# A change to a kernel

A Trainium2 kernel in Tile. Each change is traced through the code before it is run; then its result is given, and at the end why.

## The inputs

The reference program's inputs, by name, type and shape:

~~~text
L0_attn_a_x: float32 [4, 1024, 256]
L0_attn_a_W_dq: float32 [128, 256]
L0_attn_a_W_uq: float32 [256, 128]
L0_attn_a_W_dkv: float32 [128, 256]
L0_attn_a_W_uk: float32 [256, 128]
L0_attn_a_W_uv: float32 [256, 128]
L0_attn_a_W_o: float32 [256, 256]
L0_attn_b_conv_w: float32 [256, 4]
L0_attn_b_Wq: float32 [256, 128]
L0_attn_b_Wk: float32 [256, 128]
L0_attn_b_Wv: float32 [256, 256]
L0_attn_b_Wb: float32 [256, 4]
L0_attn_b_Wg: float32 [256, 256]
L0_attn_b_norm_w: float32 [64]
L0_attn_b_Wo: float32 [256, 256]
L0_ffn_wf: float32 [256, 256]
L0_ffn_uf: float32 [256, 256]
L0_ffn_bf: float32 [256]
L0_ffn_wi: float32 [256, 256]
L0_ffn_ui: float32 [256, 256]
L0_ffn_bi: float32 [256]
L0_ffn_wc: float32 [256, 256]
L0_ffn_uc: float32 [256, 256]
L0_ffn_bc: float32 [256]
L0_ffn_wo: float32 [256, 256]
L0_ffn_uo: float32 [256, 256]
L0_ffn_bo: float32 [256]
L0_ffn_in_c: float32 [256]
~~~

## The kernel

This version passes the check below. Parts that the changes do not touch are left out, as marked.

~~~python
import math
from contextlib import ExitStack
import concourse.bass as bass
import concourse.tile as tile
from concourse import mybir
from concourse.bass import ds
from concourse.masks import make_identity
from concourse._compat import with_exitstack
F32 = mybir.dt.float32
BF16 = mybir.dt.bfloat16
AF = mybir.ActivationFunctionType
ALU = mybir.AluOpType
AX = mybir.AxisListType
PSUM = bass.MemoryType.PSUM
P = 128
B, T, C = 4, 1024, 256
KC = C // P
NBP = B // 2
CH = 64
NCH = T // CH
EPS = 1e-5
NEG = -1e30
NH, HS = 16, 16
QL = KVL = 128
H, DK, DV = 4, 32, 64
# ... lines 26 to 45 stand in the diff
                nc.vector.tensor_scalar(
                    xn, x[:, g0 + i, :], mv[:, i, 0:1], rs[:, i : i + 1], ALU.subtract, ALU.mult
                )
                for kc in range(KC):
                    o = ps[:, kc, ci, :]
                    if off is not None:
                        o = ps[:, kc].rearrange("p b (c t) -> p b c t", c=2)[:, :, ci, :]
                    nc.tensor.transpose(o, xn[:, ds(kc * P, P)], k.ident)
            if off is None:
                nc.scalar.copy(dst[:, :, c : c + 2, :], ps)
            else:
                nc.scalar.copy(dst[:, :, :, ds(off + c * CH, 2 * CH)], ps)
# ... lines 58 to 69 stand in the diff
                eng = nc.sync if q == 0 else nc.scalar
                eng.dma_start(
                    out=xa[:, b, ds(4 * q, 4), :],
                    in_=x[b, ds(q * 512, 512), :].rearrange("(n p) d -> p n d", p=P),
                )
        wdqT = wp.tile([P, KC, QL], F32, name="wdqT")
# ... lines 76 to 86 stand in the diff
            wuk = pp.tile([P, KC, KVL], F32, name="wuk")
            wuv = pp.tile([P, KC, KVL], F32, name="wuv")
            woT = pp.tile([P, KC, C], F32, name="woT")
            nc.scalar.dma_start(out=wdq, in_=w["W_dq"])
            for t, n in ((wuq, "W_uq"), (wuk, "W_uk"), (wuv, "W_uv"), (woT, "W_oT")):
                nc.scalar.dma_start(out=t, in_=w[n].rearrange("(k p) m -> p k m", p=P))
            mf = pp.tile([P, P], F32, name="mf")
# ... lines 94 to 248 stand in the diff
        big = es.enter_context(tc.tile_pool(name="f_big", bufs=2))
        sm = es.enter_context(tc.tile_pool(name="f_sm", bufs=3))
        pps = es.enter_context(tc.tile_pool(name="f_ps", bufs=8, space=PSUM))
        xnT = []
        for bp in range(NBP):
            t = big.tile([P, KC, NCH, P], F32, tag="xnT", name="xnT")
            layer_norm_T(k, sm, pps, k.X[:, bp], 0, NCH, t)
            xnT.append(t)
        cur = big.tile([P, KC, T], F32, tag="c", name="c")
        for m in range(KC):
            nc.vector.tensor_copy(cur[:, m, :], f["in_c"][:, m : m + 1].broadcast_to([P, T]))
        cdup = big.tile([P, KC, NCH, 2, CH], F32, tag="cdup", name="cdup", bufs=1)
        for t in range(B):
            x = xnT[t // 2].rearrange("p k c (b t) -> p k c b t", b=2)[:, :, :, t % 2, :]
            last = t == B - 1
            new = None if last else big.tile([P, KC, T], F32, tag="c", name="c")
            for n in range(T // 512):
                cols, chunks = ds(n * 512, 512), ds(n * 8, 8)
                for m in range(KC):
                    act = []
                    for gate, fn in (("f", AF.Sigmoid), ("i", AF.Sigmoid), ("c", AF.Tanh)):
                        ps = pps.tile([P, 512], F32, tag="ps1", name="ps_gate")
                        for kc in range(KC):
                            nc.tensor.matmul(
                                ps, f["w" + gate][:, kc, ds(m * P, P)], x[:, kc, chunks, :],
                                start=kc == 0, stop=False,
                            )
                        for kc in range(KC):
                            nc.tensor.matmul(
                                ps, f["u" + gate][:, kc, ds(m * P, P)], cur[:, kc, cols],
                                start=False, stop=kc == KC - 1,
                            )
                        a = sm.tile([P, 512], F32, tag="g" + gate, name="gate")
                        nc.scalar.activation(a, ps, fn, bias=f["b" + gate][:, m : m + 1])
                        act.append(a)
                    nc.gpsimd.tensor_tensor(act[1], act[1], act[2], ALU.mult)
                    nc.vector.tensor_tensor(act[0], act[0], cur[:, m, cols], ALU.mult)
                    if last:
                        cd = cdup[:, m, chunks]
                        nc.vector.tensor_tensor(
                            cd[:, :, 0, :], act[0].rearrange("p (c t) -> p c t", t=CH),
                            act[1].rearrange("p (c t) -> p c t", t=CH), ALU.add,
                        )
                        nc.gpsimd.tensor_copy(cd[:, :, 1, :], cd[:, :, 0, :])
                    else:
                        nc.vector.tensor_tensor(new[:, m, cols], act[0], act[1], ALU.add)
            cur = new
        for c in range(NCH):
            ps = pps.tile([P, C], F32, tag="ps1", name="ps_e")
            for kc in range(KC):
                nc.tensor.matmul(ps, cdup[:, kc, c], f["uo"][:, kc, :], start=kc == 0, stop=kc == KC - 1)
            e = sm.tile([P, C], F32, tag="e", name="e")
            nc.vector.tensor_tensor(e, ps, f["bo"], ALU.add)
            for bp in range(NBP):
                ps = pps.tile([P, C], F32, tag="ps1", name="ps_h")
                for kc in range(KC):
                    nc.tensor.matmul(
                        ps, xnT[bp][:, kc, c], f["wo"][:, kc, :], start=kc == 0, stop=kc == KC - 1
                    )
                h = sm.tile([P, C], F32, tag="h", name="h")
                nc.vector.tensor_tensor(h, ps, e, ALU.add)
                nc.scalar.activation(h, h, AF.Tanh)
                xs = k.X[:, bp, c, :]
                nc.gpsimd.tensor_tensor(xs, xs, h, ALU.add)
            if out is not None and c % 4 == 3:
                store(k, out, c // 4)
def store(k, out, q):
    for bp in range(NBP):
        for b2 in range(2):
            k.nc.sync.dma_start(
                out=out[2 * bp + b2, ds(q * 4 * CH, 4 * CH), :].rearrange("(c t) d -> t c d", t=CH),
                in_=k.X[ds(b2 * CH, CH), bp, ds(4 * q, 4), :],
            )
def delta_net(k, w):
    nc, tc = k.nc, k.tc
    with ExitStack() as es:
        wp = es.enter_context(tc.tile_pool(name="d_w", bufs=1))
        big = es.enter_context(tc.tile_pool(name="d_big", bufs=1))
        sm = es.enter_context(tc.tile_pool(name="d_sm", bufs=2))
        kp = es.enter_context(tc.tile_pool(name="d_keep", bufs=3))
        pps = es.enter_context(tc.tile_pool(name="d_ps", bufs=6, space=PSUM))
        pst = es.enter_context(tc.tile_pool(name="d_state", bufs=1, space=PSUM))
        wa = wp.tile([P, KC, 512], F32, name="wa")
        wb = wp.tile([P, KC, C + H], F32, name="wb")
        wo = wp.tile([P, KC, C], F32, name="wo")
        cw = wp.tile([P, KC, 4], F32, name="cw")
        normw = wp.tile([P, DV], F32, name="normw")
        for dst, n in (
            (wa[:, :, 0:P], "Wq"), (wa[:, :, P : 2 * P], "Wk"), (wa[:, :, 2 * P :], "Wv"),
            (wb[:, :, 0:C], "Wg"), (wb[:, :, C:], "Wb"), (wo, "Wo"), (cw, "conv_w"),
        ):
            nc.sync.dma_start(out=dst, in_=w[n].rearrange("(k p) m -> p k m", p=P))
        nc.sync.dma_start(out=normw, in_=w["norm_w"].partition_broadcast(P))
        def select(ap, pattern, mul, base, op=ALU.is_ge, fill=0.0):
            nc.gpsimd.affine_select(
                out=ap, in_=ap, pattern=pattern, compare_op=op, fill=fill, base=base,
                channel_multiplier=mul,
            )
        m3 = wp.tile([P, 3, P], F32, name="m3")
# ... lines 348 to 351 left out
        nc.gpsimd.memset(m3[CH:P, 0, 0:CH], 0.0)
        nc.gpsimd.memset(m3[0:CH, 1:3, CH:P], 0.0)
        m2 = wp.tile([P, 2, P], F32, name="m2")
        nc.gpsimd.memset(m2, 0.0)
        select(m2[:, 0, :], [[-1, P]], 1, -1, ALU.not_equal, -1.0)
        select(m2[:, 1, :], [[1, P]], -1, -1, ALU.not_equal, -1.0)
# ... lines 358 to 361 left out
        for n in LEVELS:
            t = wp.tile([P, 2, CH], F32, name=f"ml{n}")
            nc.gpsimd.memset(t, 1.0)
            nb = CH // n
# ... lines 366 to 370 left out
        mbd = wp.tile([P, C], F32, name="mbd")
        nc.gpsimd.memset(mbd, 0.0)
        for h in range(H):
            nc.gpsimd.memset(mbd[ds(DK * h, DK), ds(DV * h, DV)], 1.0)
        zero = wp.tile([P, 512], F32, name="zero")
        nc.gpsimd.memset(zero, 0.0)
        ex = [wp.tile([P, 3, H, P], F32, name=f"ex{i}") for i in range(2)]
        for t in ex:
            nc.gpsimd.memset(t, 0.0)
        kx = [wp.tile([P, 2, P], F32, name=f"kx{i}") for i in range(4)]
# ... lines 381 to 383 left out
        for bp in range(NBP):
            t = pst.tile([P, 2, C], F32, name=f"st{bp}")
            nc.tensor.matmul(
                t.rearrange("p b d -> p (b d)"), zero[:, 0:P], zero, start=True, stop=True,
                skip_group_check=True,
            )
            st.append(t)
            sbd.append(wp.tile([P, 2, C], F32, name=f"sbd{bp}"))
        hist, hT = [], []
        for bp in range(NBP):
            t = wp.tile([P, KC, 2, 3], F32, name=f"hist{bp}")
            nc.gpsimd.memset(t, 0.0)
            hist.append(t)
            hT.append(big.tile([P, KC, NCH, 2, CH], F32, name=f"hT{bp}"))
        BL = 256
        def conv(bp, blk):
            xp = sm.tile([P, KC, 2, 3 + BL], F32, tag="xp", name="xp")
            nc.gpsimd.tensor_copy(xp[:, :, :, 0:3], hist[bp])
            layer_norm_T(k, sm, pps, k.X[:, bp], blk * BL // CH, (blk + 1) * BL // CH, xp, 3 - blk * BL)
            nc.gpsimd.tensor_copy(hist[bp], xp[:, :, :, BL:])
            for kc in range(KC):
                h = sm.tile([P, 2, BL], F32, tag="ch", name="ch")
                for i in range(4):
                    xs = xp[:, kc, :, ds(i, BL)]
                    if i == 0:
                        nc.vector.tensor_scalar(h, xs, cw[:, kc, 0:1], None, ALU.mult)
                    else:
                        nc.vector.scalar_tensor_tensor(
                            h, xs, cw[:, kc, i : i + 1], h, ALU.mult, ALU.add
                        )
                sg = sm.tile([P, 2, BL], F32, tag="csg", name="csg")
                nc.scalar.activation(sg, h, AF.Sigmoid)
                nc.gpsimd.tensor_tensor(
                    hT[bp][:, kc, ds(blk * BL // CH, BL // CH)].rearrange("p c b t -> p b c t"),
                    h.rearrange("p b (c t) -> p b c t", t=CH),
                    sg.rearrange("p b (c t) -> p b c t", t=CH), ALU.mult,
                )
        n_tile = 0
        def prepare(bp, c, r):
# ... lines 423 to 426 left out
            pa = pps.tile([P, 512], F32, tag="ps1", name="ps_qkv")
            for kc in range(KC):
                nc.tensor.matmul(pa, hT[bp][:, kc, c], wa[:, kc, :], start=kc == 0, stop=kc == KC - 1)
            pg = pps.tile([P, C + H], F32, tag="ps1", name="ps_gb")
            for kc in range(KC):
                nc.tensor.matmul(pg, hT[bp][:, kc, c], wb[:, kc, :], start=kc == 0, stop=kc == KC - 1)
            yield
            sg = sm.tile([P, C + H], F32, tag="sg", name="sg")
            nc.scalar.activation(sg, pg, AF.Sigmoid)
            beta = sg[:, C:]
            r.gs = kp.tile([P, H, DV], F32, tag="gs", name="gs")
            nc.vector.tensor_tensor(r.gs.rearrange("p h d -> p (h d)"), pg[:, 0:C], sg[:, 0:C], ALU.mult)
            nc.gpsimd.tensor_tensor(
                r.gs, r.gs, normw.unsqueeze(1).broadcast_to([P, H, DV]), ALU.mult
            )
            sq = sm.tile([P, 2 * H, DK], F32, tag="sq", name="sq")
            nc.scalar.activation(sq.rearrange("p h d -> p (h d)"), pa[:, 0 : 2 * P], AF.Square)
            rn = sm.tile([P, 2 * H], F32, tag="rn", name="rn")
            nc.vector.tensor_reduce(rn, sq, AX.X, ALU.add)
            nc.gpsimd.tensor_scalar(rn, rn, 1e-24, None, ALU.max)
            nc.gpsimd.tensor_tensor(rn, rn, k.mhalf, ALU.pow)
            qk = sm.tile([P, 3 * H, DK], F32, tag="qk", name="qk")
            nc.vector.tensor_tensor(
                qk[:, 0 : 2 * H, :], pa[:, 0 : 2 * P].rearrange("p (h d) -> p h d", d=DK),
                rn.unsqueeze(2).broadcast_to([P, 2 * H, DK]), ALU.mult,
            )
            kn = qk[:, H : 2 * H, :]
            nc.gpsimd.tensor_tensor(
                qk[:, 2 * H :, :], kn, beta.unsqueeze(2).broadcast_to([P, H, DK]), ALU.mult
            )
            for b2 in range(2):
                rows = ds(b2 * CH, CH)
                nc.gpsimd.tensor_copy(
                    kxt[rows, b2, :].rearrange("p (h d) -> p h d", d=DK), qk[rows, H : 2 * H, :]
                )
            r.vb = kp.tile([P, H, DV], F32, tag="vb", name="vb")
            nc.vector.tensor_tensor(
                r.vb, pa[:, 2 * P :].rearrange("p (h d) -> p h d", d=DV),
                beta.unsqueeze(2).broadcast_to([P, H, DV]), ALU.mult,
            )
            yield
            pt = pps.tile([P, 3, P], F32, tag="ps1", name="ps_qkT")
            for i in range(3):
                nc.tensor.transpose(pt[:, i, :], qk[:, ds(i * H, H), :], k.ident)
            r.qkT = kp.tile([P, 3, P], F32, tag="qkT", name="qkT")
            nc.scalar.copy(r.qkT, pt)
            for h in range(H):
                rows = ds(DK * h, DK)
                if h % 2:
                    nc.scalar.copy(e[rows, :, h, :], pt[rows, :, :])
                else:
                    nc.vector.tensor_copy(e[rows, :, h, :], pt[rows, :, :])
            yield
            aat = sm.tile([P, 2, H, P], F32, tag="aat", name="aat")
            r.pm = kp.tile([P, H, P], F32, tag="pm", name="pm")
            for i, (l, x, dst) in enumerate(((2, 1, aat[:, 0]), (1, 2, aat[:, 1]), (1, 0, r.pm))):
                ps = pps.tile([P, H, P], F32, tag="ps1", name="ps_a")
# ... lines 484 to 487 left out
                nc.vector.tensor_tensor(
                    dst, ps, m3[:, i, :].unsqueeze(1).broadcast_to([P, H, P]), ALU.mult
# ... lines 490 to 492 left out
            for s in range(2):
                nc.gpsimd.tensor_tensor(
                    t[:, s], aat[:, s], m2[:, s, :].unsqueeze(1).broadcast_to([P, H, P]), ALU.mult
                )
                nc.gpsimd.tensor_tensor(
                    t[:, s], t[:, s], k.ident.unsqueeze(1).broadcast_to([P, H, P]), ALU.add
                )
            for n in LEVELS:
                yield
# ... lines 502 to 504 left out
                py = pps.tile([P, 2, H, CH], F32, tag="ps1", name="ps_yz")
# ... lines 506 to 508 left out
                yz = sm.tile([P, 2, H, CH], F32, tag="yz", name="yz")
                nc.vector.tensor_tensor(
                    yz[:, s0:], py[:, s0:],
                    ml[n][:, s0:, :].unsqueeze(2).broadcast_to([P, len(sides), H, CH]), ALU.mult,
                )
                yield
                pw = pps.tile([P, 2, H, CH], F32, tag="ps1", name="ps_w")
# ... lines 516 to 522 left out
        def step(bp, c, r):
            first, last = c == 0, c == NCH - 1
            if first:
                z = r.vb.rearrange("p h d -> p (h d)")
            else:
                pz = pps.tile([P, C], F32, tag="ps1", name="ps_z")
                for b2 in range(2):
                    nc.tensor.matmul(
                        pz[ds(b2 * CH, CH), :], r.qkT[:, 2, ds(b2 * CH, CH)], sbd[bp][:, b2, :],
                        start=True, stop=True,
                    )
                z = sm.tile([P, C], F32, tag="z", name="z")
                nc.vector.tensor_tensor(z, r.vb.rearrange("p h d -> p (h d)"), pz, ALU.subtract)
            yield
            pu = pps.tile([P, C], F32, tag="ps1", name="ps_u")
            for h in range(H):
                nc.tensor.matmul(pu[:, ds(h * DV, DV)], r.t[:, 1, h, :], z[:, ds(h * DV, DV)], start=True, stop=True)
            u = sm.tile([P, C], F32, tag="u", name="u")
            nc.scalar.copy(u, pu)
            yield
            po = pps.tile([P, C], F32, tag="ps1", name="ps_o")
            if not first:
                for b2 in range(2):
                    nc.tensor.matmul(
                        po[ds(b2 * CH, CH), :], r.qkT[:, 0, ds(b2 * CH, CH)], sbd[bp][:, b2, :],
                        start=True, stop=False, skip_group_check=True,
                    )
            if not last:
                for b2 in range(2):
                    nc.tensor.matmul(
                        st[bp][:, b2, :], r.kx[:, b2, :], u, start=False, stop=True, skip_group_check=True
                    )
                nc.vector.tensor_tensor(
                    sbd[bp], st[bp], mbd.unsqueeze(1).broadcast_to([P, 2, C]), ALU.mult
                )
            for h in range(H):
                cols = ds(h * DV, DV)
                nc.tensor.matmul(
                    po[:, cols], r.pm[:, h, :], u[:, cols], start=first, stop=True, skip_group_check=True
                )
            yield
            pov = po.rearrange("p (h d) -> p h d", d=DV)
            sq = sm.tile([P, H, DV], F32, tag="osq", name="osq")
            nc.scalar.activation(sq, pov, AF.Square)
            ms = sm.tile([P, H], F32, tag="ms", name="ms")
            nc.vector.tensor_reduce(ms, sq, AX.X, ALU.add)
            nc.gpsimd.tensor_scalar(ms, ms, 1.0 / DV, EPS, ALU.mult, ALU.add)
            nc.gpsimd.tensor_tensor(ms, ms, k.mhalf[:, 0:H], ALU.pow)
            og = sm.tile([P, H, DV], F32, tag="og", name="og")
            nc.vector.tensor_tensor(og, pov, r.gs, ALU.mult)
            nc.gpsimd.tensor_tensor(og, og, ms.unsqueeze(2).broadcast_to([P, H, DV]), ALU.mult)
            yield
            pt = pps.tile([P, KC, P], F32, tag="ps1", name="ps_oT")
            for kc in range(KC):
                nc.tensor.transpose(pt[:, kc, :], og[:, ds(2 * kc, 2), :], k.ident)
            oT = sm.tile([P, KC, P], F32, tag="oT", name="oT")
            nc.scalar.copy(oT, pt)
            yield
            pf = pps.tile([P, C], F32, tag="ps1", name="ps_f")
            for kc in range(KC):
                nc.tensor.matmul(pf, oT[:, kc, :], wo[:, kc, :], start=kc == 0, stop=kc == KC - 1)
            xs = k.X[:, bp, c, :]
            nc.vector.tensor_tensor(xs, pf, xs, ALU.add)
        def in_turn(runs):
            while runs:
                runs = [g for g in runs if next(g, runs) is not runs]
        for bp in range(NBP):
            conv(bp, 0)
        tiles = [[Ctx() for _ in range(NCH)] for _ in range(NBP)]
        in_turn([prepare(bp, 0, tiles[bp][0]) for bp in range(NBP)])
        for c in range(NCH):
            runs = [step(bp, c, tiles[bp][c]) for bp in range(NBP)]
            if c + 1 < NCH:
                runs += [prepare(bp, c + 1, tiles[bp][c + 1]) for bp in range(NBP)]
            in_turn(runs)
# ... lines 598 to 601 left out
def model_kernel(ctx, tc, w, out):
    nc = tc.nc
    k = Ctx()
    k.nc, k.tc = nc, tc
    const = ctx.enter_context(tc.tile_pool(name="const", bufs=1))
    k.X = const.tile([P, NBP, NCH, C], F32, name="X")
    k.ident = const.tile([P, P], F32, name="ident")
    make_identity(nc, k.ident)
    k.mhalf = const.tile([P, 8], F32, name="mhalf")
    nc.gpsimd.memset(k.mhalf, -0.5)
    attention(k, w, w["x"])
    fw = ctx.enter_context(tc.tile_pool(name="ffn_w", bufs=1))
    f = {}
    for g in "fico":
        for a in "wu":
            t = fw.tile([P, KC, C], F32, name=f"ffn_{a}{g}")
            nc.sync.dma_start(out=t, in_=w[f"{a}{g}T"].rearrange("(k p) m -> p k m", p=P))
# ... lines 619 to 623 left out
    f["bo"] = fw.tile([P, C], F32, name="ffn_bo")
# ... lines 625 to 628 left out
_INS = [
# ... lines 630 to 654 left out
    ("woT", "L0_ffn_wo", True),
# ... lines 656 to 659 left out
def kernel(**inputs):
# ... lines 661 to 667 left out
    for name, of, transposed in _INS:
        a = _np.asarray(inputs[of])
        a = _np.ascontiguousarray(a.T if transposed else a)
# ... lines 671 to 674 left out
    out = nc.dram_tensor("out_0_dram", (B, T, C), F32, kind="ExternalOutput").ap()
# ... lines 676 to 679 left out
~~~

## The check

Each version is built for the chip and then run in the instruction-level simulator with its race detector on. The run must end, and the outputs must be finite and agree with the reference within bounds. A version can fail by a data race, a semaphore race, a deadlock, NaN or inf, wrong values, a read of memory that it has not written, or a refusal by the build. The simulator fills memory that was never written with NaN and refuses most reads of bytes that still belong to an earlier tile. Tile gives a tile its slot at its first write; tiles of one tag take their slots in the order in which the code first writes them, while other ready work may be reordered; a deadlock over slots is found when the kernel is built.

## Change 1, to the kernel above

~~~diff
--- before.py
+++ after.py
@@ -26,20 +26,21 @@
 LEVELS = (2, 4, 8, 16, 32)
 class Ctx:
     pass
-def layer_norm_T(k, pool, psp, x, c0, c1, dst, off=None):
+def layer_norm_T(k, pool, psp, x, c0, c1, dst, off=None, tag="ps1"):
     nc = k.nc
     for g0 in range(c0, c1, 4):
+        n = min(4, c1 - g0)
         stats = pool.tile([P, 4, 6], F32, tag="ln_stats", name="ln_stats")
         mv = pool.tile([P, 4, 2], F32, tag="ln_mv", name="ln_mv")
         rs = pool.tile([P, 4], F32, tag="ln_rs", name="ln_rs")
-        for ci in range(4):
+        for ci in range(n):
             nc.vector.bn_stats(stats[:, ci, :], x[:, g0 + ci, :])
             nc.vector.bn_aggr(mv[:, ci, :], stats[:, ci, :])
-        nc.gpsimd.tensor_scalar(rs, mv[:, :, 1], EPS, None, ALU.add)
-        nc.gpsimd.tensor_tensor(rs, rs, k.mhalf[:, 0:4], ALU.pow)
-        for cp in range(2):
+        nc.gpsimd.tensor_scalar(rs[:, :n], mv[:, :n, 1], EPS, None, ALU.add)
+        nc.gpsimd.tensor_tensor(rs[:, :n], rs[:, :n], k.mhalf[:, 0:n], ALU.pow)
+        for cp in range(n // 2):
             c = g0 + 2 * cp
-            ps = psp.tile([P, KC, 2, P], F32, tag="ps1", name="ln_ps")
+            ps = psp.tile([P, KC, 2, P], F32, tag=tag, name="ln_ps")
             for ci in range(2):
                 xn = pool.tile([P, C], F32, tag="ln_xn", name="ln_xn")
                 i = 2 * cp + ci
@@ -58,12 +59,15 @@
 def attention(k, w, x):
     nc, tc = k.nc, k.tc
     NT = T // P
+    NG = NH // 4
+    ROW = 16
     with ExitStack() as es:
         wp = es.enter_context(tc.tile_pool(name="a_w", bufs=1))
         big = es.enter_context(tc.tile_pool(name="a_big", bufs=2))
-        sm = es.enter_context(tc.tile_pool(name="a_sm", bufs=3))
-        pps = es.enter_context(tc.tile_pool(name="a_ps1", bufs=1, space=PSUM))
-        pbig = es.enter_context(tc.tile_pool(name="a_ps2", bufs=2, space=PSUM))
+        sm = es.enter_context(tc.tile_pool(name="a_sm", bufs=2))
+        pms = es.enter_context(tc.tile_pool(name="a_psm", bufs=1, space=PSUM))
+        pys = es.enter_context(tc.tile_pool(name="a_psy", bufs=1, space=PSUM))
+        pss = es.enter_context(tc.tile_pool(name="a_pss", bufs=6, space=PSUM))
         xa = wp.tile([P, B, NT, C], F32, name="xa")
         for b in range(B):
             for q in range(2):
@@ -76,11 +80,34 @@
         wdkvT = wp.tile([P, KC, KVL], F32, name="wdkvT")
         nc.sync.dma_start(out=wdqT, in_=w["W_dqT"].rearrange("(k p) m -> p k m", p=P))
         nc.sync.dma_start(out=wdkvT, in_=w["W_dkvT"].rearrange("(k p) m -> p k m", p=P))
-        nh = wp.tile([P, NH, KVL], F32, name="nh")
+        wq = wp.tile([P, NG, 4, 32], F32, name="wq")
+        wk = wp.tile([P, NG, 4, 32], F32, name="wk")
         ve = wp.tile([P, C], F32, name="ve")
+        nc.gpsimd.memset(wq, 0.0)
+        nc.gpsimd.memset(wk, 0.0)
+        kb = wp.tile([P, 1], F32, name="kb")
+        nc.gpsimd.memset(kb, 0.0)
+        for j in range(4):
+            nc.gpsimd.affine_select(
+                out=kb, in_=kb, compare_op=ALU.not_equal, fill=-1.0, base=-(32 * j + ROW),
+                pattern=[[0, 1]], channel_multiplier=1,
+            )
+        mask = wp.tile([P, 512], F32, name="mask")
+        nc.gpsimd.memset(mask, 0.0)
+        nc.gpsimd.affine_select(
+            out=mask[:, 384:], in_=mask[:, 384:], compare_op=ALU.is_ge, fill=NEG, base=0,
+            pattern=[[-1, P]], channel_multiplier=1,
+        )
         identb = wp.tile([P, P], BF16, name="identb")
         nc.vector.tensor_copy(identb, k.ident)
         mb = wp.tile([P, P], BF16, name="mb")
+        mx = [wp.tile([P, 4, 4, 32], F32, name=f"mx{i}") for i in range(2)]
+        for t in mx:
+            nc.gpsimd.memset(t, 0.0)
+        vb = [wp.tile([P, NT, NH, 32], F32, name=f"vb{i}") for i in range(2)]
+        for t in vb:
+            nc.gpsimd.memset(t, 0.0)
+            nc.gpsimd.memset(t[:, :, :, ROW : ROW + 1], 1.0)
         with tc.tile_pool(name="a_prep", bufs=1) as pp:
             wdq = pp.tile([P, C], F32, name="wdq")
             wuq = pp.tile([P, KC, QL], F32, name="wuq")
@@ -94,155 +121,207 @@
             nc.gpsimd.memset(mf, 0.0)
             nc.gpsimd.affine_select(
                 out=mf, in_=mf, compare_op=ALU.is_ge, fill=NEG, base=0,
-                pattern=[[-1, P]], channel_multiplier=1,
+                pattern=[[1, P]], channel_multiplier=-1,
             )
             nc.vector.tensor_copy(mb, mf)
-            mh = pp.tile([P, 8, KVL], F32, name="mh")
-            nc.gpsimd.memset(mh, 1.0)
-            for mul, base in ((1, 0), (-1, HS - 1)):
-                nc.gpsimd.affine_select(
-                    out=mh, in_=mh, compare_op=ALU.is_ge, fill=0.0, base=base,
-                    pattern=[[-HS * mul, 8], [0, KVL]], channel_multiplier=mul,
-                )
+            ps = pss.tile([P, KC, P], F32, tag="s", name="ps_wq")
+            for kc in range(KC):
+                nc.tensor.transpose(ps[:, kc, :], wuq[:, kc, :], k.ident)
+            nc.scalar.activation(
+                wq[:, :, :, 0:HS], ps.rearrange("p k (g j d) -> p (k g) j d", j=4, d=HS),
+                AF.Copy, scale=1.0 / math.sqrt(HS),
+            )
             p1 = pp.tile([P, KVL], F32, name="p1")
-            ps = pps.tile([P, 512], F32, tag="ps1", name="ps_p1")
-            for kc in range(KC):
-                nc.tensor.matmul(ps[:, :KVL], wuq[:, kc, :], wuk[:, kc, :], start=kc == 0, stop=kc == KC - 1)
-            nc.vector.tensor_copy(p1, ps[:, :KVL])
-            for kc in range(KC):
-                ps = pps.tile([P, 512], F32, tag="ps1", name="ps_ke")
-                nc.tensor.matmul(ps[:, :KVL], wdq[:, ds(kc * P, P)], p1, start=True, stop=True)
-                kex = pp.tile([P, 8, KVL], F32, tag=f"kex{kc}", name="kex")
-                nc.vector.tensor_tensor(
-                    kex, mh, ps[:, :KVL].unsqueeze(1).broadcast_to([P, 8, KVL]), ALU.mult
-                )
-                for n in range(2):
-                    ps = pbig.tile([P, 2, 512], F32, tag="ps2", name="ps_nh")
-                    nc.tensor.matmul(
-                        ps[:, 0, :], wuq[:, kc, :], kex[:, ds(4 * n, 4), :].rearrange("p h l -> p (h l)"),
-                        start=True, stop=True,
-                    )
-                    nc.scalar.activation(
-                        nh[:, ds(8 * kc + 4 * n, 4), :].rearrange("p h l -> p (h l)"), ps[:, 0, :],
-                        AF.Copy, scale=1.0 / math.sqrt(HS),
-                    )
-            ps = pps.tile([P, 512], F32, tag="ps1", name="ps_ve")
-            for kc in range(KC):
-                nc.tensor.matmul(ps[:, :C], wuv[:, kc, :], woT[:, kc, :], start=kc == 0, stop=kc == KC - 1)
-            nc.vector.tensor_copy(ve, ps[:, :C])
+            ps = pss.tile([P, KVL], F32, tag="s", name="ps_p1")
+            for kc in range(KC):
+                nc.tensor.matmul(ps, wuq[:, kc, :], wuk[:, kc, :], start=kc == 0, stop=kc == KC - 1)
+            nc.vector.tensor_copy(p1, ps)
+            ps = pss.tile([P, C], F32, tag="s", name="ps_ke")
+            nc.tensor.matmul(ps, p1, wdq, start=True, stop=True)
+            nc.vector.tensor_copy(
+                wk[:, :, :, 0:HS], ps.rearrange("p (g j d) -> p g j d", j=4, d=HS)
+            )
+            ps = pss.tile([P, C], F32, tag="s", name="ps_ve")
+            for kc in range(KC):
+                nc.tensor.matmul(ps, wuv[:, kc, :], woT[:, kc, :], start=kc == 0, stop=kc == KC - 1)
+            nc.vector.tensor_copy(ve, ps)
+        lat = {}
         def latents(b):
-            xnT = big.tile([P, KC, NT, P], F32, tag="xnT", name="xnT")
-            layer_norm_T(k, sm, pps, xa[:, b], 0, NT, xnT)
+            xnT = big.tile([P, KC, NT, P], F32, tag="xnT", name="xnT", bufs=1)
             qd = big.tile([P, T], F32, tag="qd", name="qd")
             ckv = big.tile([P, T], F32, tag="ckv", name="ckv")
-            v = big.tile([P, NT, C], F32, tag="v", name="v")
-            for n in range(T // 512):
-                for dst, wt in ((qd, wdqT), (ckv, wdkvT)):
-                    ps = pps.tile([P, 512], F32, tag="ps1", name="ps_lat")
-                    for kc in range(KC):
+            lat[b] = qd, ckv
+            v = vb[b % 2]
+            def project(n, dst, wt):
+                ps = pms.tile([P, 512], F32, tag="m", name="ps_lat")
+                for kc in range(KC):
+                    nc.tensor.matmul(
+                        ps, wt[:, kc, :], xnT[:, kc, ds(4 * n, 4), :].rearrange("p n t -> p (n t)"),
+                        start=kc == 0, stop=kc == KC - 1,
+                    )
+                nc.scalar.copy(dst[:, ds(n * 512, 512)], ps)
+            def values_of(j):
+                ps = pms.tile([P, 2, C], F32, tag="m", name="ps_v")
+                for i in range(2):
+                    nc.tensor.matmul(ps[:, i, :], ckv[:, ds((j + i) * P, P)], ve, start=True, stop=True)
+                nc.scalar.copy(
+                    v[:, ds(j, 2), :, 0:HS], ps.rearrange("p n (h d) -> p n h d", d=HS)
+                )
+            out = []
+            for n in range(2):
+                for i in range(0, 4, 2):
+                    c = 4 * n + i
+                    out.append(lambda c=c: layer_norm_T(k, sm, pms, xa[:, b], c, c + 2, xnT, tag="m"))
+                out.append(lambda n=n: project(n, ckv, wdkvT))
+                out.append(lambda n=n: project(n, qd, wdqT))
+                for j in range(4 * n, 4 * n + 4, 2):
+                    out.append(lambda j=j: values_of(j))
+            return out
+        units = [Ctx() for _ in range(B * NG)]
+        for i, u in enumerate(units):
+            u.b, u.g = divmod(i, NG)
+        def features(u):
+            u.k = big.tile([P, T], F32, tag="k", name="k", bufs=3)
+            u.q = big.tile([P, T], F32, tag="q", name="q")
+            qd, ckv = lat[u.b]
+            def make(dst, wt, src, n):
+                ps = pms.tile([P, 512], F32, tag="m", name="ps_qk")
+                nc.tensor.matmul(
+                    ps, wt[:, u.g].rearrange("p j r -> p (j r)"), src[:, ds(n * 512, 512)],
+                    start=True, stop=True,
+                )
+                if dst is u.k:
+                    nc.scalar.activation(dst[:, ds(n * 512, 512)], ps, AF.Identity, bias=kb)
+                else:
+                    nc.scalar.copy(dst[:, ds(n * 512, 512)], ps)
+            return [
+                lambda a=a, n=n: make(*a, n) for n in range(2) for a in ((u.k, wk, ckv), (u.q, wq, qd))
+            ]
+        def greatest(u):
+            u.qa = big.tile([P, T], F32, tag="qa", name="qa")
+            for qt in range(NT):
+                m = mx[qt // 4]
+                wd = (qt + 1) * P
+                m0 = None
+                for c in range(0, wd, 512):
+                    n = min(512, wd - c)
+                    last = c + n == wd
+                    if not last:
+                        m0 = sm.tile([P, 4], F32, tag="m0", name="m0")
+                    for j in range(4):
+                        rows = ds(32 * j, 32)
+                        ps = pss.tile([P, 512], F32, tag="s", name="ps_s")
                         nc.tensor.matmul(
-                            ps, wt[:, kc, :], xnT[:, kc, ds(4 * n, 4), :].rearrange("p n t -> p (n t)"),
-                            start=kc == 0, stop=kc == KC - 1,
+                            ps[:, :n], u.q[rows, ds(qt * P, P)], u.k[rows, ds(c, n)], start=True, stop=True
                         )
-                    nc.vector.tensor_copy(dst[:, ds(n * 512, 512)], ps)
-                for j in range(0, 4, 2):
-                    ps = pps.tile([P, 2, C], F32, tag="ps1", name="ps_v")
+                        if last:
+                            junk = sm.tile([P, 512], BF16, tag="junk", name="junk")
+                            nc.vector.tensor_tensor_reduce(
+                                out=junk[:, :n], in0=ps[:, :n], in1=mask[:, 512 - n :], scale=1.0,
+                                scalar=-3e38 if m0 is None else m0[:, j : j + 1], op0=ALU.add,
+                                op1=ALU.max, accum_out=m[:, qt % 4, j, ROW : ROW + 1],
+                            )
+                        else:
+                            nc.vector.tensor_reduce(m0[:, j : j + 1], ps[:, :n], AX.X, ALU.max)
+                    if last and qt % 4 == 3:
+                        pt = pms.tile([P, 512], F32, tag="m", name="ps_mx")
+                        for i in range(4):
+                            nc.tensor.transpose(
+                                pt[:, ds(i * P, P)], m[:, i].rearrange("p j r -> p (j r)"), k.ident
+                            )
+                        cols = ds(qt // 4 * 512, 512)
+                        nc.vector.tensor_tensor(u.qa[:, cols], pt, u.q[:, cols], ALU.add)
+                    yield
+        waiting = []
+        def values(u, half, kt, p, q0, y):
+            last = kt == 4 * half + 3
+            for j in range(4):
+                nc.tensor.matmul(
+                    y[ds(32 * j, 32), q0:], vb[u.b % 2][:, kt, 4 * u.g + j, :], p[:, j, q0:],
+                    start=kt == 0, stop=last,
+                )
+            if not last:
+                return
+            ys = sm.tile([P, 512], F32, tag="ys", name="ys")
+            nc.scalar.copy(ys, y)
+            pt = pms.tile([P, 4, 4, 32], F32, tag="m", name="ps_yT")
+            for i in range(4):
+                nc.tensor.transpose(
+                    pt[:, i].rearrange("p j r -> p (j r)"), ys[:, ds(i * P, P)], k.ident
+                )
+            rec = sm.tile([P, 4, 4], F32, tag="rec", name="rec")
+            nc.vector.reciprocal(rec, pt[:, :, :, ROW])
+            yt = sm.tile([P, 4, 4, HS], F32, tag="yt", name="yt")
+            nc.vector.tensor_tensor(
+                yt, pt[:, :, :, 0:HS], rec.unsqueeze(3).broadcast_to([P, 4, 4, HS]), ALU.mult
+            )
+            xs = xa[:, u.b, ds(4 * half, 4), ds(u.g * 4 * HS, 4 * HS)]
+            nc.gpsimd.tensor_tensor(xs, xs, yt.rearrange("p n j d -> p n (j d)"), ALU.add)
+            if u.g == NG - 1:
+                for qt in range(4 * half, 4 * half + 4):
                     for i in range(2):
+                        nc.sync.dma_start(
+                            out=k.X[ds(u.b % 2 * CH, CH), u.b // 2, 2 * qt + i, :],
+                            in_=xa[ds(i * CH, CH), u.b, qt, :],
+                        )
+        def attend(u):
+            for half in range(2):
+                y = None
+                for kt in range(4 * half + 4):
+                    q0 = max(0, kt * P - half * 512)
+                    n = 512 - q0
+                    p = sm.tile([P, 4, 512], F32, tag="p", name="p", bufs=3)
+                    diag = kt >= 4 * half
+                    tiles = []
+                    for j in range(4):
+                        ps = pss.tile([P, 512], F32, tag="s", name="ps_sT")
+                        if diag:
+                            nc.tensor.matmul(ps[:, :P], identb, mb, start=True, stop=True)
+                        tiles.append(ps)
+                    for j, ps in enumerate(tiles):
+                        rows = ds(32 * j, 32)
                         nc.tensor.matmul(
-                            ps[:, i, :], ckv[:, ds((4 * n + j + i) * P, P)], ve, start=True, stop=True
+                            ps[:, :n], u.k[rows, ds(kt * P, P)], u.qa[rows, ds(half * 512 + q0, n)],
+                            start=not diag, stop=True, skip_group_check=diag,
                         )
-                    nc.vector.tensor_copy(v[:, ds(4 * n + j, 2), :], ps)
-            return qd, ckv, v
-        load = {"vector": 0.0, "scalar": 0.0}
-        def evac(out, in_, n):
-            if load["vector"] < load["scalar"]:
-                load["vector"] += 64 + n
-                nc.vector.tensor_copy(out, in_)
-            else:
-                load["scalar"] += 64 + 0.8 * n
-                nc.scalar.copy(out, in_)
-        def scores(tl, h):
-            it = Ctx()
-            it.tl, it.h = tl, h
-            wd = (tl.qt + 1) * P
-            ps = pbig.tile([P, T], F32, tag="ps2", name="ps_s")
-            for n in range(0, wd, 512):
-                wn = min(512, wd - n)
-                last = n + wn == wd
-                nc.tensor.matmul(
-                    ps[:, ds(n, wn)], tl.ql[:, h, :], tl.ckv[:, ds(n, wn)], start=True, stop=not last
-                )
-            nc.tensor.matmul(ps[:, ds(tl.qt * P, P)], identb, mb, start=False, stop=True)
-            nm = sm.tile([P, 1], F32, tag="nm", name="nm")
-            nc.vector.tensor_reduce(nm, ps[:, :wd], AX.X, ALU.max, negate=True)
-            it.p = sm.tile([P, T], F32, tag="p", name="p", bufs=4)
-            load["vector"] += 64 + wd
-            load["scalar"] += 128 + 0.8 * wd
-            nc.scalar.activation(
-                it.p[:, :wd], ps[:, :wd], AF.Exp, bias=nm, accum_out=tl.sums[:, h : h + 1]
-            )
-            return it
-        def turn(it):
-            n = it.tl.qt + 1
-            it.pt = sm.tile([P, NT, P], F32, tag="pt", name="pt")
-            for j in range(0, n, 4):
-                m = min(4, n - j)
-                ps = pbig.tile([P, 4, P], F32, tag="ps_t", name="ps_t")
-                for i in range(m):
-                    nc.tensor.transpose(ps[:, i, :], it.p[:, ds((j + i) * P, P)], k.ident)
-                evac(it.pt[:, ds(j, m), :], ps[:, :m, :], m * P)
-        def values(it):
-            tl, cols = it.tl, ds(it.h * HS, HS)
-            for j in range(tl.qt + 1):
-                nc.tensor.matmul(
-                    tl.y[:, cols], it.pt[:, j, :], tl.v[:, j, cols], start=j == 0, stop=j == tl.qt
-                )
-            if it.h == NH - 1:
-                rec = sm.tile([P, NH], F32, tag="rec", name="rec")
-                nc.vector.reciprocal(rec, tl.sums)
-                xs = xa[:, tl.b, tl.qt, :]
-                yt = sm.tile([P, NH, HS], F32, tag="yt", name="yt")
-                nc.vector.tensor_tensor(
-                    yt, tl.y.rearrange("p (h d) -> p h d", d=HS),
-                    rec.unsqueeze(2).broadcast_to([P, NH, HS]), ALU.mult,
-                )
-                nc.gpsimd.tensor_tensor(xs, xs, yt.rearrange("p h d -> p (h d)"), ALU.add)
-                for i in range(2):
-                    nc.sync.dma_start(
-                        out=k.X[ds(tl.b % 2 * CH, CH), tl.b // 2, 2 * tl.qt + i, :],
-                        in_=xa[ds(i * CH, CH), tl.b, tl.qt, :],
-                    )
-        nxt = latents(0)
-        scored, turned = [], []
-        def advance(new):
-            if turned:
-                values(turned.pop(0))
-            if len(scored) == 2 or (scored and new is None):
-                turned.append(scored.pop(0))
-                turn(turned[-1])
-            if new is not None:
-                scored.append(new)
-        for b in range(B):
-            qd, ckv, v = nxt
-            for qt in range(NT):
-                tl = Ctx()
-                tl.b, tl.qt, tl.ckv, tl.v = b, qt, ckv, v
-                tl.ql = sm.tile([P, NH, P], F32, tag="ql", name="ql", bufs=2)
-                for h in range(0, NH, 4):
-                    ps = pps.tile([P, 4, P], F32, tag="ps1", name="ps_ql")
-                    for i in range(4):
-                        nc.tensor.matmul(
-                            ps[:, i, :], nh[:, h + i, :], qd[:, ds(qt * P, P)], start=True, stop=True
-                        )
-                    evac(tl.ql[:, ds(h, 4), :], ps, 4 * P)
-                tl.sums = sm.tile([P, NH], F32, tag="sums", name="sums")
-                tl.y = pps.tile([P, C], F32, tag="ps_y", name="ps_y")
-                for h in range(NH):
-                    advance(scores(tl, h))
-                if qt == NT - 3 and b + 1 < B:
-                    nxt = latents(b + 1)
-        while scored or turned:
-            advance(None)
+                        nc.scalar.activation(p[:, j, q0:], ps[:, :n], AF.Exp)
+                    if len(waiting) == 2:
+                        values(*waiting.pop(0))
+                    if y is None:
+                        y = pys.tile([P, 512], F32, tag="y", name="ps_y")
+                    waiting.append((u, half, kt, p, q0, y))
+                    yield
+        STEPS = 12
+        for f in latents(0) + features(units[0]) + features(units[1]):
+            f()
+        for _ in greatest(units[0]):
+            pass
+        lats = []
+        for i, u in enumerate(units):
+            back = []
+            if u.g == 0 and u.b + 1 < B:
+                lats = latents(u.b + 1)
+                back += lats[: len(lats) // 2]
+            if u.g == 1 and u.b + 1 < B:
+                back += lats[len(lats) // 2 :]
+            if i + 2 < len(units):
+                back += features(units[i + 2])
+            runs = [attend(u)]
+            if i + 1 < len(units):
+                runs.insert(0, greatest(units[i + 1]))
+            done = 0
+            for step in range(STEPS):
+                for r in runs:
+                    next(r)
+                upto = len(back) * (step + 1) // STEPS
+                for f in back[done:upto]:
+                    f()
+                done = upto
+            for r in runs:
+                for _ in r:
+                    pass
+        while waiting:
+            values(*waiting.pop(0))
 def ffn(k, f, out=None):
     nc, tc = k.nc, k.tc
     with ExitStack() as es:
~~~

### Trace

1. Hunks in order.
- `layer_norm_T`: adds `tag` and `n = min(4, c1 - g0)`; slices stats, `mv`, `rs` to `n`; PSUM tag becomes a parameter.
- Pools: PSUM tags "m" (1), "y" (1), "s" (6); `a_sm` bufs 3 to 2.
- Constants: `wq`, `wk`, `kb`, `mask`, `mx`, `vb` in `a_w`.
- Prep: `mb` mask transposed; `wq`, `wk`, `ve` built through "s".
- `latents` becomes a list of closures; new `features`, `greatest`, `attend`; `values` is rewritten.
- Driver: 16 units, 12 steps each, deferred list `waiting`.

2. `layer_norm_T`. Attention calls `c, c + 2`, so n=2: `stats[:, 0:2]` and `mv[:, 0:2]` are written, only `[:n]` is read, and `range(n // 2)` makes one trip. Delta passes four chunks and ffn sixteen, so n stays 4 and the tag "ps1". Closed.

3. Space. PSUM: 1+1+6 = 8 banks, and every tile is at most 512 fp32. SBUF per partition, padded to 32 bytes: const 32768+512+32 = 33312. `a_w`: xa 32768, wdqT/wdkvT 2048, wq/wk 4096, ve 1024, kb 32, mask 2048, identb/mb 512, mx 4096, vb 32768: 79392. `a_big`: 8192+8192+8192+12288+8192+8192 = 53248. `a_sm`: 192+64+64+2048+64+2048+24576+4096+128+2048 = 35328. `a_prep`: 1024·4+2048+512+512 = 7168. The total is 208448, against about 208 KiB: about 4,400 spare. The Trainium skill's SBUF page gives that usable figure only as approximate, so this fits without much room.

4. Prep algebra. With q[c] = Σ wuq[c,l]·qd[l], transposing `wuq[:, kc, :]` gives [l, c], and `p (k g) j d` merges k (stride 128) with g (stride 64, count 2), a single step. Old `ps_ke` was wdqᵀ·p1 = [c, l]; `matmul(ps, p1, wdq)` gives [l, c]. Head 4g+j lands on rows 32j..32j+15; the rest is zero by `memset`. `kb` is -1 at 16, 48, 80, 112, because `p-(32j+16) != 0` keeps zero elsewhere. Closed.

5. Does the max subtraction come out right? `u.q` row 16 is 0, so `greatest` sees plain q·k. `mx` is zero except at ROW; its transpose added to `u.q` puts m in row 32j+16 of `qa`, where `u.k` has -1, giving s-m. An inexact m cancels, since the sum comes from `vb` column ROW = 1.0 under the same m. `junk` in BF16 is never read; `accum_out` is F32. For qt=2, n=384 and `mask[:, 128:]` ends in the causal block. For qt=5, c=0 fills `m0` by reduce, then n=256 uses `mask[:, 256:]` with `m0` as seed. `ps` is the only PSUM tensor input. Whether the builder takes a pointer `scalar` in `tensor_tensor_reduce` cannot be seen.

6. Causal mask in the transposed scores: `mf` keeps f-p >= 0, that is q >= k. At half=1, kt=5: q0=128, n=384, and columns 0..127 of `ps` are the diagonal block. `matmul(ps[:, :P], identb, mb, start=True, ...)` clears the bank's bits and sets columns 0..127. The next matmul, `start=not diag` = False over `:n`, adds on 0..127 and overwrites 128..383, as the Trainium skill's PSUM page states. Closed.

7. Row tiles. Operands start at partitions 32j on both sides, and 0/32/64/96 are legal positions. The four j write four separate tiles, so concurrent row tiles never share a bank. The diagonal pair does share one: a 128-row matmul, then a 32-row one at row 32j. Can these collide? The skill's PSUM collision is measured for different row tiles of one tiling mode; here the first occupies all four row groups, so the second's rows overlap it, and the TensorE page has matmuls starting and completing in program order. No failure follows; this remains the least settled access.

8. `values`. Four matmuls write `y[ds(32*j, 32), q0:]`: one bank, four quadrants, one start each. At kt=0, q0 is 0 in both halves, so all 512 columns get their bits; later kt add to a suffix only. `p[:, j, q0:]` reads exactly what the Exp wrote. Stop falls at kt=3 or 7 on columns 384..511; old `scores` likewise started wide and stopped on 128 columns without skipping the group check. Rows 17..31 receive zeros, so `ys` is fully finite. ROW sums are positive because each query's greatest causal key, shifted by that maximum, gives an Exp of about 1.

9. Generators. `yield` in `greatest` sits inside `for c`: 4·1 + 4·2 = 12. `attend` yields 4+8 = 12. `STEPS = 12` calls of `next` never meet StopIteration; the trailing loops finish them.

10. Slots. `p` has 3: two in `waiting` plus the one being written; the slot's former owner was popped one step earlier. "y" has 1: `tile()` comes early, but the first write is in the deferred `values`, after the FIFO has popped the former half's last kt, whose `copy(ys, y)` was issued there. "s" has 6: at most four are opened before their evacuations, which are independent of later tiles. "m" has 1: each use is written and evacuated inside one closure. `k` has 3: units i (attend), i+1 (greatest), i+2 (features). `q` has 2: i+1, i+2; unit i's q ended in the previous iteration. `qa` has 2. `qd`/`ckv`: b's last reader is features of unit 4b+3, issued in iteration 4b+1; b+2 first writes in 4b+4. Every slot wait points at earlier work, so no cycle.

11. Fixed buffer `vb[b % 2]`. Could the next latents overwrite values still needed by `waiting`? Iteration 4b+4 starts to fill `vb` for b+2. Its `back` has 6+4 = 10 items; `values_of(0)` is item 4, run when `10*(step+1)//12` reaches 5, at step 5. The two leftover `values` of unit 4b+3 pop at steps 0 and 1. The write is traced after both reads. Closed.

12. First reads. `features(units[i+2])` for a new b is built at iteration 4b+2; `lat[b+1]` was set at 4b, and both halves of its closures ran in 4b and 4b+1. `greatest(units[i+1])` uses features finished in iteration i-1. Before the loop, `latents(0)`, two features and `greatest(units[0])` run in full. `xa` for b is normalised before any `values` adds into it; its DMA is traced after the g=3 add and takes the old `k.X` indices.

13. Weighing. No certain fault was met. Residual risks are the diagonal's 128-row then 32-row writes into one bank, the reduce instruction's operand forms, and about 4,400 bytes of room. The riskiest access is the diagonal accumulate, closed by `start=not diag` after a `start=True` that clears the bank's bits and sets columns 0..127. The forecast is a pass.

Verdict before the run: it passes the check (chance of passing: 75 in 100).

### Result

The version passed the check. It also gave the right result on a Trainium2 chip.

## Why change 1 passed

A near version produced NaN or inf:

~~~text
NonfiniteError: dt.float32@ps_sT_516_set:[[512, 128], [1, 512]]_acted has 173 nonfinite elements, 0.26397705078125%
~~~

From that version to this one:

~~~diff
--- before.py
+++ after.py
@@ -99,4 +99,7 @@
             pattern=[[-1, P]], channel_multiplier=1,
         )
+        identb = wp.tile([P, P], BF16, name="identb")
+        nc.vector.tensor_copy(identb, k.ident)
+        mb = wp.tile([P, P], BF16, name="mb")
         mx = [wp.tile([P, 4, 4, 32], F32, name=f"mx{i}") for i in range(2)]
         for t in mx:
@@ -115,4 +118,11 @@
             for t, n in ((wuq, "W_uq"), (wuk, "W_uk"), (wuv, "W_uv"), (woT, "W_oT")):
                 nc.scalar.dma_start(out=t, in_=w[n].rearrange("(k p) m -> p k m", p=P))
+            mf = pp.tile([P, P], F32, name="mf")
+            nc.gpsimd.memset(mf, 0.0)
+            nc.gpsimd.affine_select(
+                out=mf, in_=mf, compare_op=ALU.is_ge, fill=NEG, base=0,
+                pattern=[[1, P]], channel_multiplier=-1,
+            )
+            nc.vector.tensor_copy(mb, mf)
             ps = pss.tile([P, KC, P], F32, tag="s", name="ps_wq")
             for kc in range(KC):
@@ -262,18 +272,18 @@
                     n = 512 - q0
                     p = sm.tile([P, 4, 512], F32, tag="p", name="p", bufs=3)
+                    diag = kt >= 4 * half
+                    tiles = []
                     for j in range(4):
+                        ps = pss.tile([P, 512], F32, tag="s", name="ps_sT")
+                        if diag:
+                            nc.tensor.matmul(ps[:, :P], identb, mb, start=True, stop=True)
+                        tiles.append(ps)
+                    for j, ps in enumerate(tiles):
                         rows = ds(32 * j, 32)
-                        ps = pss.tile([P, 512], F32, tag="s", name="ps_sT")
                         nc.tensor.matmul(
                             ps[:, :n], u.k[rows, ds(kt * P, P)], u.qa[rows, ds(half * 512 + q0, n)],
-                            start=True, stop=True,
+                            start=not diag, stop=True, skip_group_check=diag,
                         )
                         nc.scalar.activation(p[:, j, q0:], ps[:, :n], AF.Exp)
-                    if kt >= 4 * half:
-                        d = p[:, :, ds(q0, P)]
-                        nc.gpsimd.affine_select(
-                            out=d, in_=d, compare_op=ALU.is_ge, fill=0.0, base=0,
-                            pattern=[[0, 4], [1, P]], channel_multiplier=-1,
-                        )
                     if len(waiting) == 2:
                         values(*waiting.pop(0))
~~~

The easiest place to break is the Exp on a diagonal tile. `greatest` takes each query's maximum over causal keys only: `wd` stops at the query's tile and `mask` fills its later keys with `NEG`. For an allowed key the shifted score is therefore at most about zero. A later key in the diagonal block has no such bound, and fp32 Exp overflows if its score exceeds the maximum by roughly 89.

The passing version masks first. `nc.tensor.matmul(ps[:, :P], identb, mb, start=True, stop=True)` puts about -1e30 on the later keys. The score matmul with `start=not diag` adds there and overwrites the remaining columns, so Exp gives 0. That add-or-overwrite rule is the Trainium skill's PSUM page on `has_written` bits; the overflow rule is arithmetic on the code.

The near version ran `AF.Exp` on unmasked scores and zeroed later keys afterwards with `affine_select(... fill=0.0 ...)` on `p`. Its message names a `ps_sT` result ending in `_acted`, with 173 nonfinite elements; 173 of 512·128 = 65536 is the printed 0.26397705078125%. That points to the Exp output, before the select. The message does not name the trip, but the tile is a diagonal one: tiles with `kt < 4 * half` hold only allowed keys, and the version that passes computes them with the same matmul and Exp.

The trace in hindsight. The forecast was right. Step 6 decided it: it follows the mask matmul, the cleared bits and the add over columns 0..127. Step 5 adds that the shift is the causal maximum. Neither says that an unmasked later key could overflow Exp, which is the fault the near version met, so the real risk is closed only in its mechanics.

The space total of 208448 recounts, as do the 12 yields and the ten `back` items.

The result settles the doubts of step 3 (room), step 5 (pointer `scalar` in `tensor_tensor_reduce`) and step 13. For step 7, a 128-row write then 32-row writes into one bank, the chip's right result adds evidence for this kernel.

To carry over. When a causal softmax is shifted by a maximum over allowed keys only, check that disallowed scores are masked before Exp; zeroing them afterwards leaves the Exp output free to overflow.
